# A change to a kernel

A Trainium2 kernel in raw Bass. Each change is traced through the code before it is run; then its result is given, and at the end why.

## The inputs

The reference program's inputs, by name, type and shape:

~~~text
x: float32 [4, 512, 256]
ctx_1024: float32 [4, 512, 256]
g_xattn: float32 [1]
g_ffn: float32 [1]
L0_xattn_Wq: float32 [256, 256]
L0_xattn_bq: float32 [256]
L0_xattn_Wk: float32 [256, 256]
L0_xattn_bk: float32 [256]
L0_xattn_Wv: float32 [256, 256]
L0_xattn_bv: float32 [256]
L0_xattn_Wf: float32 [16, 64]
L0_xattn_bf: float32 [64]
L0_xattn_Wo: float32 [256, 256]
L0_xattn_bo: float32 [256]
L0_ffn_index_b: int32 [512]
L0_ffn_index_t: int32 [512]
L0_ffn_sw1: float32 [128, 256]
L0_ffn_sb1: float32 [128]
L0_ffn_sw2: float32 [128, 256]
L0_ffn_sb2: float32 [128]
L0_ffn_sw3: float32 [256, 128]
L0_ffn_sb3: float32 [256]
L0_ffn_s_ln_g: float32 [128]
L0_ffn_s_ln_b: float32 [128]
L0_ffn_sg_w: float32 [1, 256]
L0_ffn_sg_b: float32 [1]
L0_ffn_eg_w: float32 [8, 256]
L0_ffn_eg_b: float32 [8]
L0_ffn_exp_bias: float32 [8]
L0_ffn_ew1: float32 [8, 128, 256]
L0_ffn_eb1: float32 [8, 128]
L0_ffn_ew2: float32 [8, 128, 256]
L0_ffn_eb2: float32 [8, 128]
L0_ffn_ew3: float32 [8, 256, 128]
L0_ffn_eb3: float32 [8, 256]
L0_ffn_sel_ln_g: float32 [128]
L0_ffn_sel_ln_b: float32 [128]
~~~

## The kernel

This version passes the check below. Parts that the changes do not touch are left out, as marked.

~~~python
from contextlib import ExitStack
import concourse.bass as bass
from concourse import mybir
P = 128
F32 = mybir.dt.float32
F32R = mybir.dt.float32r
BF16 = mybir.dt.bfloat16
I32 = mybir.dt.int32
U32 = mybir.dt.uint32
ALU = mybir.AluOpType
ACT = mybir.ActivationFunctionType
AX_X = mybir.AxisListType.X
LN_EPS = 1e-5
ATT_EPS = 1e-8
def flamingo_block(nc, x, ctx_t, w_q, w_k, w_v, w_o, w_f_diag, rows_a, rows_b, cols, sw12, sw3, w_gate, ew, eb, index,
                   ident, part_mask, out):
    NB, S, D = 4, 512, x.shape[1]
    N = NB * S
    T = S // P
    KD = D // P
# ... lines 21 to 23 left out
    H = sw3.shape[0]
    E = w_gate.shape[1] - 1
    EP = E // 2
    MT = index.shape[2]
    M = MT * P
    EC = ew.shape[1]
# ... lines 30 to 32 left out
    R_SB, R_GB, R_XB = 0, 2 * H + D, 2 * H + D + E + 1
# ... lines 34 to 36 left out
    def by_tile(a):
        return a.rearrange("(g p) d -> p g d", p=P)
    def by_k(a):
        return a.rearrange("(k p) n -> p k n", p=P)
    with ExitStack() as ctx:
        def sb(name, shape, dt=F32):
            return ctx.enter_context(nc.sbuf_tensor(name, shape, dt))
        def sb_split(name, shape):
            return sb(name + "_hi", shape, F32R), sb(name + "_lo", shape, F32R)
        def sem(name):
            return ctx.enter_context(nc.semaphore(name))
# ... lines 48 to 51 left out
        ew2 = sb_split("ews", [P, EC, 512])
# ... lines 53 to 55 left out
        pm_sb = sb("pm_sb", [P, part_mask.shape[1]])
        wg_sb = sb("wg_sb", [P, KD, E + 1])
        ident_sb = sb("ident_sb", [P, P])
        ident_bf = sb("ident_bf", [P, P], BF16)
        ones_sb = sb("ones_sb", [P, 2 * HD])
        ones3 = sb("ones3", [P, P], BF16)
        bias3 = sb("bias3", [P, 2 * H + D], BF16)
# ... lines 63 to 68 left out
        xs = sb("xs", [P, NB * T, D])
        x1 = xs
        ctx_sb = sb("ctx_sb", [P, KD, S])
        ctx2 = sb_split("ctx", [P, KD, S])
# ... lines 73 to 108 left out
        ebs = qf[:, 4:8, :]
        xgn, base, fin = xs[:, 0:4, :], xs[:, 4:8, :], xs[:, 8:12, :]
        acc_h, acc_y = xs[:, 12:16, :], ctx_sb[:].rearrange("p k (n d) -> p (k n) d", d=D)
        part_h = (x_cur[:], at[:].rearrange("p k (n d) -> p (k n) d", d=D))
        part_y = (xn[:], ew_st[:, 0:2, :].rearrange("p k (n d) -> p (k n) d", d=D))
# ... lines 114 to 116 left out
        zTm2 = tuple(a[:, 1, :].rearrange("p (i q) -> p i q", q=P) for a in aT2)
# ... lines 118 to 120 left out
        sidx = sb("sidx", [P, MT], U32)
# ... lines 122 to 140 left out
        stm = sb("stm", [P, MT, 6])
        mvm = sb("mvm", [P, MT, 2])
        vem = sb("vem", [P, MT])
# ... lines 144 to 155 stand in the diff
        consts_ready, tanh_ready, tbo_ready, bf_consts, parts = (
            sem(n) for n in ("consts_ready", "tanh_ready", "tbo_ready", "bf_consts", "parts"))
        st1_ready, mv1_ready, ve_ready = (sem(n) for n in ("st1_ready", "mv1_ready", "ve_ready"))
        x_cur_in, cur_ready, held, pool_held, act_held = (
            sem(n) for n in ("x_cur_in", "cur_ready", "held", "pool_held", "act_held"))
        (w_hi, w_lo, ctx0_hi, ctx_hi, ctx_ready, ew_hi, ew_lo, kT_hi, kT_ready, xnT_hi, xnT_ready, qT_hi, qT_ready,
# ... lines 162 to 169 stand in the diff
                             "qf_ready", "kvs_ready", "kvd_zero", "kvd_ready", "den_ready", "rden_ready", "at_ready",
                             "x1_ready"))
        st2_ready, mv2_ready = (sem(n) for n in ("st2_ready", "mv2_ready"))
        pe_h, pe_zt, pe_y = (sem(n) for n in ("pe_h", "pe_zt", "pe_y"))
        (sg_ready, hu_ready, hz_ready, st3_ready, mv3_ready, ve3_ready, rs3_ready,
         zn_ready, z_hi, zT_ready, sh_ready, yo_ready) = (
            sem(n) for n in ("sg_ready", "hu_ready", "hz_ready", "st3_ready",
                             "mv3_ready", "ve3_ready", "rs3_ready", "zn_ready", "z_hi", "zT_ready", "sh_ready",
                             "yo_ready"))
        idx_step, idx_ready, dve_g, rsg_ready, xgn_ready, pe_xgt, xgT_hi, xgT_ready, pe_gate, gate_added, sc_ready = (
            sem(n) for n in ("idx_step", "idx_ready", "dve_g", "rsg_ready", "xgn_ready", "pe_xgt", "xgT_hi", "xgT_ready",
                             "pe_gate", "gate_added", "sc_ready"))
        rank_ready, route_step, dif_ready, swt_ready, oh_ready, oh3_ready, pe_oht, ohT_ready, pe_eb, ebs_ready = (
            sem(n) for n in ("rank_ready", "route_step", "dif_ready", "swt_ready", "oh_ready", "oh3_ready", "pe_oht",
                             "ohT_ready", "pe_eb", "ebs_ready"))
        cw_ready, base_step = sem("cw_ready"), sem("base_step")
        (h_pick, h_two, h_half, y_pick, y_two, y_half, f_step) = (
            sem(n) for n in ("h_pick", "h_two", "h_half", "y_pick", "y_two", "y_half", "f_step"))
        h_sum, y_sum = sem("h_sum"), sem("y_sum")
        (pe_hm, h_part, hs_ready, sgm_ready, dve_m, ve_m_ready, rsm_ready, znm_ready, pe_ztm, zm_hi, zTm_ready,
         pe_ym, y_part, base_ready, fin_ready) = (
            sem(n) for n in ("pe_hm", "h_part", "hs_ready", "sgm_ready", "dve_m", "ve_m_ready", "rsm_ready", "znm_ready",
                             "pe_ztm", "zm_hi", "zTm_ready", "pe_ym", "y_part", "base_ready", "fin_ready"))
# ... lines 193 to 195 left out
        def row2(a, n):
            return rows2_sb[:, a:a + n]
        def col(a):
            return cols_sb[:, a:a + 1]
        def bc(a, n):
            return a.unsqueeze(1).to_broadcast([P, n, a.shape[1]])
        def bcl(a, n):
            return a.unsqueeze(2).to_broadcast([P, a.shape[1], n])
# ... lines 204 to 206 left out
        SPLITS = [(staged(n, w[0]), w, s_, v) for n, (w, s_, v) in enumerate(
            ((wk2, in_wk, 16), (wv2, in_wv, 16), (wq2, in_wq, 16), (wf2, in_wf, 16), (wo2, in_wo, 16),
             (sw12_2, in_ffn, 32), (sw3_2, in_ffn, 32)))]
        W_K, W_V, W_Q, W_F, W_O, W_SW12, W_SW3 = (n + 1 for n in range(7))
        @block.sync
        def _(sp):
# ... lines 213 to 219 stand in the diff
            sp.dma_start(rows_sb[:], rows_a.partition_broadcast(P)).then_inc(in_rows, 16)
            sp.dma_start(rows2_sb[:], rows_b.partition_broadcast(P)).then_inc(in_moe, 16)
            sp.dma_start(SPLITS[4][0], by_k(w_o)).then_inc(in_wo, 16)
            sp.dma_start(SPLITS[5][0], by_k(sw12)).then_inc(in_ffn, 16)
            sp.dma_start(SPLITS[6][0], sw3).then_inc(in_ffn, 16)
            for n in range(3):
                sp.dma_start(eb_st[n * E:n * E + E, :], eb).then_inc(in_moe, 16)
            sp.dma_start(xs[:, T:NB * T, :], xv[:, T:NB * T, :]).then_inc(in_x, 16)
            sp.dma_start(ew_st[:], ew[:, 0:ECB, :]).then_inc(in_ew, 16)
            sp.dma_start(wg_sb[:], by_k(w_gate)).then_inc(in_wg, 16)
            s1, s2, o = by_tile(scratch_x1), by_tile(scratch_sh), by_tile(out)
# ... lines 231 to 237 stand in the diff
            def store_x1(b):
                sp.wait_ge(x1_ready, 2 * b + 2)
                sp.dma_start(s1[:, bass.ds(b * T, T), :], x1[:, bass.ds(b * T, T), :]).then_inc(x1_stored, 16)
            sp.wait_ge(in_x, 16)
            load_cur(1)
            with sp.Fori(1, NB - 1) as b:
                load_batch(b)
                sp.wait_ge(xn_ready, 4 * b + 4)
# ... lines 246 to 248 left out
            with sp.Fori(0, NB - 1) as b:
                sp.wait_ge(xn_ready, 4 * b + 4 * NB)
                load_cur(b)
                store_x1(b + 1)
            sp.wait_ge(xn_ready, 8 * NB - 4)
            load_cur(NB - 1)
            with sp.Fori(0, NB) as b:
                sp.wait_ge(sh_ready, 2 * b + 4)
                sp.dma_start(s2[:, bass.ds(b * T, T), :], sh).then_inc(sh_stored, 16)
                sp.wait_ge(yo_ready, 2 * b + 4)
                sp.dma_start(o[:, bass.ds(b * T, T), :], yo).then_inc(out_stored, 16)
            sp.wait_ge(scattered, 16 * MT)
        @block.tensor
        def _(pe):
            def mm3(dst, lhs, rhs, start, stop):
                pe.matmul(dst, lhs[0], rhs[0], start=start, stop=False)
                pe.matmul(dst, lhs[1], rhs[0], start=False, stop=False)
                return pe.matmul(dst, lhs[0], rhs[1], start=False, stop=stop)
            def cut(pair, *at):
                return tuple(a[at] for a in pair)
            ALL = slice(None)
            def tok(t):
                return slice(t * P, (t + 1) * P)
            def transposes(src, dst, k, done):
                for t in range(T):
                    last = pe.transpose(dst[:, t * P:(t + 1) * P], src[:, t, k * P:(k + 1) * P], ident_sb[:])
                last.then_inc(done, 1)
            def rows_t(n, waits):
                pe.wait_ge(xn_ready, 4 * n + 4)
                for k in range(KD):
                    if waits:
                        pe.wait_ge(xnT_hi, 2 * n - 1 + k)
                    transposes(xn, bank[k], k, pe_xt)
            def out_proj(b, dsts):
                pe.wait_ge(aT_ready, 2 * b + 2)
                for n, dst in enumerate(dsts):
                    for t in (2 * n, 2 * n + 1):
                        for k in range(KD):
                            last = mm3(halves(dst)[:, t % 2, :], cut(aT2, ALL, k, tok(t)), cut(wo2, ALL, k),
                                       k == 0, k == KD - 1)
                    last.then_inc(pe_wo, 1)
            def query_features(b, p):
                if p < 4:
                    pe.wait_ge(kf_added, 8 * b + p + 5)
                else:
                    pe.wait_ge(qf_ready, 8 * b + p - 3)
                mm3(bank[2 + p % 4][:], cut(wf2, ALL, slice((p % PG) * P, (p % PG + 1) * P)), cut(qT2, ALL, p // PG),
                    True, True).then_inc(pe_qf, 1)
# ... lines 297 to 307 stand in the diff
                    pe.wait_ge(w_lo, W_V)
                for n in range(2):
                    pe.wait_ge(xnT_hi, 2 * b + 1 + n)
                    for t in (2 * n, 2 * n + 1):
                        for k in range(KD):
                            last = mm3(halves(bank[n])[:, t % 2, :], cut(ctx2, ALL, k, tok(t)), cut(wv2, ALL, k),
                                       k == 0, k == KD - 1)
                    last.then_inc(pe_v, 1)
                if first:
                    pe.wait_ge(w_lo, W_Q)
                pe.wait_ge(xnT_ready, 2 * b + 2)
                for m in range(KD):
                    pe.wait_ge(kT_hi, 2 * b + 1 + m)
                    for k in range(KD):
                        last = mm3(bank[6 + m][:], cut(wq2, ALL, k, tok(m)), cut(xnT2, ALL, k), k == 0, k == KD - 1)
                    last.then_inc(pe_q, 1)
                if first:
# ... lines 325 to 333 stand in the diff
                        pe.wait_ge(at_ready, 2 * b - 1 + j // 2)
                    t, c = j // 2, j % 2
                    mm3(bank[2 + j % 4][:], cut(kT2, ALL, c, tok(t)), cut(wf2, ALL), True, True).then_inc(pe_kf, 1)
# ... lines 337 to 341 left out
                if first:
# ... lines 343 to 352 left out
                for c in range(KD):
                    for g in range(PG):
                        p = PG * c + g
                        last = pe.matmul(quarters(bank[6])[32 * g:32 * g + 32, KD + c, :], ones_sb[:],
                                         kf_sum[:, P * p:P * (p + 1)], start=True, stop=True)
                last.then_inc(pe_kv, 1)
                query_features(b, 6)
                pe.wait_ge(kvs_ready, b + 1)
                for n in range(2 * KD):
                    last = pe.transpose(quarters(bank[6])[:, n, :], kvs[:, n, :], ident_sb[:])
                last.then_inc(pe_kvt, 1)
                query_features(b, 7)
                if not first:
# ... lines 366 to 378 stand in the diff
                attention(b, False)
            def bias(dst, at_):
                pe.matmul(dst, ones3[:], bias3[:, at_:at_ + 256], start=True, stop=False)
            def ffn_up(b, n):
                for t in (2 * n, 2 * n + 1):
                    dst = halves(bank[6 + n])[:, t % 2, :]
                    bias(dst, R_SB)
                    for k in range(KD):
                        last = mm3(dst, cut(xnT2, ALL, k, tok(t)), cut(sw12_2, ALL, k), False, k == KD - 1)
                last.then_inc(pe_h, 1)
# ... lines 389 to 393 left out
            def z_t(b):
                pe.wait_ge(zn_ready, 4 * b + 4)
                for t in range(T):
                    last = pe.transpose(bank[4][:, t * P:(t + 1) * P], zn[:, t, :], ident_sb[:])
                last.then_inc(pe_zt, 1)
            def ffn_down(b):
                pe.wait_ge(zT_ready, b + 1)
                pe.wait_ge(x1_ready, 2 * NB)
                for n in range(2):
                    pe.wait_ge(sh_ready, 2 * b + 1 + n)
                    pe.wait_ge(yo_ready, 2 * b + 1 + n)
                    for t in (2 * n, 2 * n + 1):
                        dst = halves(bank[2 + n])[:, t % 2, :]
                        bias(dst, R_SB + 2 * H)
                        last = mm3(dst, cut(zT2, ALL, tok(t)), cut(sw3_2, ALL), False, True)
                    last.then_inc(pe_y, 1)
            pe.wait_ge(w_lo, W_SW3)
            pe.wait_ge(bf_consts, 3)
# ... lines 412 to 430 left out
            pe.wait_ge(in_wg, 16)
            pe.wait_ge(hz_ready, 2 * NB)
            for t in range(MT):
                for k in range(KD):
                    last = pe.matmul(bank[7][:, t * (E + 1):(t + 1) * (E + 1)], full[:, k, t * P:(t + 1) * P],
                                     wg_sb[:, k, :], start=(k == 0), stop=(k == KD - 1))
            last.then_inc(pe_gate, 1)
            def expert_up(t, j):
                if t and j < 2:
                    pe.wait_ge(h_pick, 4 * (t - 1) + 2 * j + 2)
                elif t:
                    pe.wait_ge(h_part, 4 * (t - 1) + 2 * j - 2)
                for k in range(KD):
                    last = mm3(bank[j][:], cut(xgT2, ALL, k, tok(t)), cut(ew2, ALL, k * EP + j), k == 0, k == KD - 1)
                last.then_inc(pe_hm, 1)
            def expert_bias(t):
                if t:
                    pe.wait_ge(ebs_ready, t)
                pe.matmul(bank[7][:], ohT[:, t, :], eb3p[:], start=True, stop=True).then_inc(pe_eb, 1)
            def z_expert_t(t):
# ... lines 451 to 454 left out
                    pe.wait_ge(z_hi, NB)
                pe.transpose(bank[4][:, 0:P], znm[:, t % 2, :], ident_sb[:]).then_inc(pe_ztm, 1)
            def expert_down(t):
# ... lines 458 to 470 stand in the diff
            for j in range(2):
                expert_up(0, j)
            pe.wait_ge(oh3_ready, 1)
            bank7_bf = bank[7][:].bitcast(BF16)
            for t in range(MT):
                last = pe.transpose(bank7_bf[0:3 * E, t * P:(t + 1) * P], oh3[:, t, :, :].rearrange("p r e -> p (r e)"),
                                    ident_bf[:])
            last.then_inc(pe_oht, 1)
# ... lines 479 to 481 left out
            expert_bias(0)
            for j in range(2, EP):
                pe.wait_ge(yo_ready, 2 * NB + 1 + j - 2)
                expert_up(0, j)
                expert_bias(j - 1)
            expert_up(1, 0)
            expert_bias(MT - 1)
            for j in range(1, EP):
                expert_up(1, j)
            pe.wait_ge(ebs_ready, MT)
            for t in range(MT):
                z_expert_t(t)
                if t + 2 < MT:
                    for j in range(EP):
                        expert_up(t + 2, j)
# ... lines 497 to 503 stand in the diff
                st, w, s_, v = SPLITS[n]
                act.wait_ge(s_, v)
                act.activation(w[0][:], st, ACT.Copy).then_inc(w_hi, 1)
            def split_evac(dst, m, src, hi_sem, b=None):
                kw = {} if b is None else {"bias": b}
                f = ACT.Copy if b is None else ACT.Identity
# ... lines 510 to 517 stand in the diff
                for k in range(KD):
                    act.wait_ge(pe_xt, 2 * n + 1 + k)
                    act.wait_ge(low_taken, total + k)
                    split_evac(xnT2, k, bank[k], xnT_hi)
            def keys_evac(b, first):
                for m in range(KD):
                    act.wait_ge(pe_k, 2 * b + 1 + m)
                    if not first:
                        act.wait_ge(xnT_ready, 2 * b + 1 + m)
                    split_evac(kT2, m, bank[6 + m], kT_hi, col(C_BK + m))
            def output_hi(b, v_total):
                act.wait_ge(pe_v, v_total)
                act.sem_inc(act_held, 1)
                for c in range(KD):
                    act.wait_ge(at_ready, 2 * b + 1 + c)
                    act.activation(aT2[0][:, c, :], at[:, c, :], ACT.Copy).then_inc(aT_hi, 1)
            def expert_hi(b):
                act.wait_ge(in_ew, 16 * b + 16)
                act.sem_inc(act_held, 1)
                for n in range(ECB):
                    act.activation(ew2[0][:, b * ECB + n, :], ew_st[:, n, :], ACT.Copy).then_inc(ew_hi, 1)
            def attention(b, first):
                if first:
                    act.wait_ge(in_rows, 16)
                    act.activation(tanh_g[:], row(R_GX, 2), ACT.Tanh).then_inc(tanh_ready, 1)
                    act.wait_ge(in_cols, 16)
# ... lines 544 to 547 left out
                else:
                    keys_evac(b, first)
                    output_hi(b - 1, 2 * b + 2)
                for m in range(KD):
                    act.wait_ge(pe_q, 2 * b + 1 + m)
                    if first:
# ... lines 554 to 561 left out
                for p in range(PAIRS):
                    if p == 2:
                        expert_hi(b)
                    if p == 6:
                        act.wait_ge(pe_kv, b + 1)
                        act.activation(kvs[:], quarters(bank[6]), ACT.Copy).then_inc(kvs_ready, 1)
                    act.wait_ge(pe_qf, 8 * b + p + 1)
                    if first and p == 0:
                        act.wait_ge(w_lo, W_SW3)
# ... lines 571 to 577 stand in the diff
            attention(0, True)
            with act.Fori(1, NB) as b:
                attention(b, False)
            def rows_hi(n):
                for k in range(KD):
                    act.wait_ge(pe_xt, 2 * n + 1 + k)
                    act.activation(xnT2[0][:, k, :], bank[k][:], ACT.Copy).then_inc(xnT_hi, 1)
            def gate_sigmoid(b, n, first=False):
                act.wait_ge(pe_h, 2 * b + 1 + n)
                if not first:
                    act.wait_ge(hz_ready, 2 * b)
                act.activation(sg[:, 2 * n:2 * n + 2, :], halves(bank[6 + n])[:, :, 0:H], ACT.Sigmoid).then_inc(sg_ready, 1)
# ... lines 590 to 593 left out
            def shared_evac(b):
                for n in range(2):
                    act.wait_ge(pe_y, 2 * b + 1 + n)
                    act.wait_ge(sh_stored, 16 * b + 16)
                    act.activation(sh[:, 2 * n:2 * n + 2, :], halves(bank[2 + n]), ACT.Copy).then_inc(sh_ready, 1)
# ... lines 599 to 611 left out
            for k in range(KD):
                act.wait_ge(pe_xgt, k + 1)
                act.activation(full[:, k, :], bank[k][:], ACT.Copy)
                act.activation(xgT2[0][:, k, :], bank[k][:], ACT.Copy).then_inc(xgT_hi, 1)
# ... lines 616 to 620 left out
            act.activation(ohT[:], bank[7][:].bitcast(BF16)[0:3 * E, 0:MT * P].rearrange("p (t q) -> p t q", t=MT),
                           ACT.Copy).then_inc(ohT_ready, 1)
# ... lines 623 to 626 left out
            def pick(t, banks, made, dst, free, done):
                if t >= 2:
                    act.wait_ge(free, t - 1)
                for j in range(2):
                    act.wait_ge(made, EP * t + j + 1)
                    for par in range(2):
                        act.activation(dst[t % 2][:, 2 * j + par, :], halves(banks(j))[:, par, :], ACT.Copy,
                                       scale=oh[:, t, 2 * j + par:2 * j + par + 1]).then_inc(done, 1)
# ... lines 635 to 641 stand in the diff
            def expert_gate(t):
                act.wait_ge(hs_ready, t + 1)
                act.activation(sgm[:, t % 2, :], acc_h[:, 2 * (t % 2), 0:H], ACT.Sigmoid).then_inc(sgm_ready, 1)
            def expert_z(t):
                act.wait_ge(pe_ztm, t + 1)
                if t >= 2:
                    act.wait_ge(zTm_ready, t - 1)
                    act.wait_ge(pe_ym, EP * (t - 1))
# ... lines 650 to 658 stand in the diff
            expert_z(0)
            for t in range(1, MT):
                expert_gate(t)
# ... lines 662 to 667 left out
        def _(dve):
            def low(dst, whole, hi, done):
                return dve.tensor_tensor(dst, whole, hi.bitcast(F32), ALU.subtract).then_inc(done, 1)
            def stats(src, st, mv, n, st_sem, mv_sem, total, by_register):
                for t in range(n):
                    last = dve.bn_stats(st[:, t, :], src(t))
                last.then_inc(st_sem, 1)
                aggregate(st, mv, n, st_sem, mv_sem, total, total, by_register)
            def aggregate(st, mv, n, st_sem, mv_sem, st_total, mv_total, by_register):
# ... lines 677 to 679 left out
                for t in range(n):
                    last = dve.bn_aggr(mv[:, t, :], st[:, t, :])
                last.then_inc(mv_sem, 1)
                dve.wait_ge(mv_sem, mv_total)
            def weight_lo(n):
                st, w, s_, v = SPLITS[n]
                dve.wait_ge(w_hi, n + 1)
                low(w[1][:], st, w[0][:], w_lo)
            def x_stats(b):
                stats(lambda t: xs[:, T * b + t, :], st1[:, T * b:T * b + T, :], mv1[:, T * b:T * b + T, :], T,
                      st1_ready, mv1_ready, b + 1, False)
                dve.tensor_scalar(ve[:, T * b:T * b + T], mv1[:, T * b:T * b + T, 1], LN_EPS, None, ALU.add)\
                   .then_inc(ve_ready, 1)
                dve.tensor_scalar(nm[:, T * b:T * b + T], mv1[:, T * b:T * b + T, 0], -1.0, None, ALU.mult)\
                   .then_inc(ve_ready, 1)
            def bf16_parts(whole, dst, m1, m2, count):
                for n, m in enumerate((m1, m2)):
                    dve.tensor_copy(dst, whole).then_inc(parts, 1)
                    dve.wait_ge(parts, count + 2 * n + 1)
                    dve.scalar_tensor_tensor(whole, dst, m, whole, ALU.mult, ALU.add).then_inc(parts, 1)
                    dve.wait_ge(parts, count + 2 * n + 2)
                dve.tensor_copy(dst, whole).then_inc(parts, 1)
            dve.sem_inc(yo_ready, 2)
            dve.sem_inc(out_stored, 16)
# ... lines 704 to 706 left out
            dve.memset(att_eps[:], ATT_EPS).then_inc(bf_consts, 1)
            step = [0]
            def link(sem_, ins):
# ... lines 710 to 715 stand in the diff
                link(idx_step, dve.tensor_copy(v, idx_i[:, n, :]))
                link(idx_step, dve.tensor_scalar(neg, v, 0.0, float(size), ALU.is_lt, ALU.mult))
                link(idx_step, dve.tensor_tensor(v, v, neg, ALU.add))
# ... lines 719 to 721 left out
            link(idx_step, dve.scalar_tensor_tensor(idf[:, 6, :], idf[:, 0, :], float(S), idf[:, 1, :], ALU.mult, ALU.add))
            link(idx_step, dve.tensor_copy(gidx[:], idf[:, 6, :]))
            link(idx_step, dve.tensor_tensor(idf[:, 7, :], idf[:, 4, :], idf[:, 5, :], ALU.mult))
            link(idx_step, dve.tensor_scalar(idf[:, 7, :], idf[:, 7, :], -float(N), float(N), ALU.mult, ALU.add))
            link(idx_step, dve.tensor_tensor(idf[:, 6, :], idf[:, 6, :], idf[:, 7, :], ALU.add))
# ... lines 727 to 745 stand in the diff
            dve.wait_ge(tanh_ready, 1)
            dve.tensor_scalar(tbo[:], row(R_BO, D), tanh_g[:, 0:1], None, ALU.mult).then_inc(tbo_ready, 1)
            dve.wait_ge(in_rows, 16)
            dve.wait_ge(kvd_zero, 1)
            def output_lo(b):
                for c in range(KD):
                    dve.wait_ge(aT_hi, 2 * b + c + 1)
                    low(aT2[1][:, c, :], at[:, c, :], aT2[0][:, c, :], aT_ready)
            def residual(b, srcs):
                for n, src in enumerate(srcs):
                    dve.wait_ge(xb_ready, b + 1)
                    dve.wait_ge(pe_wo, 2 * b + 1 + n)
                    rows = bass.ds(b * T + 2 * n, 2)
                    dve.scalar_tensor_tensor(x1[:, rows, :], halves(src), tanh_g[:, 0:1], xs[:, rows, :], ALU.mult, ALU.add)\
                       .then_inc(x1_ready, 1)
            def x1_stats(b):
# ... lines 762 to 764 left out
                rows = bass.ds(b * T + NB * T, T)
# ... lines 766 to 768 left out
            def attention(b, first):
                for n in range(2):
                    dve.wait_ge(pe_v, 2 * b + 1 + n)
                    dve.tensor_tensor(vv[:, 2 * n:2 * n + 2, :], halves(bank[n]), bc(row(R_BV, D), 2), ALU.add)\
# ... lines 773 to 780 stand in the diff
                                      ALU.add).then_inc(kf_added, 1)
                if first:
                    dve.wait_ge(in_x, 16)
                    for n in range(1, NB):
                        x_stats(n)
                else:
                    x1_stats(b - 1)
                for n in range(ECB):
                    dve.wait_ge(ew_hi, b * ECB + n + 1)
                    low(ew2[1][:, b * ECB + n, :], ew_st[:, n, :], ew2[0][:, b * ECB + n, :], ew_lo)
                dve.wait_ge(pe_kvt, b + 1)
# ... lines 792 to 794 left out
                    dve.tensor_copy(dst[64 * a:64 * a + 64, :, HD * a:HD * a + HD],
                                    src[64 * a:64 * a + 64, :, HD * a:HD * a + HD]).then_inc(kvd_ready, 1)
                for c in range(KD):
# ... lines 798 to 803 stand in the diff
                attention(b, False)
            output_lo(NB - 1)
            def swiglu(b):
                for n in range(2):
                    dve.wait_ge(sg_ready, 2 * b + 1 + n)
                    two = slice(2 * n, 2 * n + 2)
                    dve.tensor_tensor(hu[:, two, :], halves(bank[6 + n])[:, :, 0:H], sg[:, two, :], ALU.mult)\
                       .then_inc(hu_ready, 1)
                for n in range(2):
                    two = slice(2 * n, 2 * n + 2)
                    dve.wait_ge(hu_ready, 2 * b + 1 + n)
                    dve.tensor_tensor(hz[:, two, :], halves(bank[6 + n])[:, :, H:2 * H], hu[:, two, :], ALU.mult)\
# ... lines 816 to 822 left out
            def swiglu_norm(b, first):
                dve.wait_ge(rs3_ready, b + 1)
                dve.wait_ge(ve3_ready, 2 * b + 2)
                if not first:
# ... lines 827 to 834 left out
            def shared_out(b):
                for n in range(2):
                    dve.wait_ge(sh_ready, 2 * b + 3 + n)
                    dve.wait_ge(out_stored, 16 * b + 16)
                    dve.scalar_tensor_tensor(yo[:, 2 * n:2 * n + 2, :], halves(bank[2 + n]), tanh_g[:, 1:2],
                                             x1[:, bass.ds(b * T + 2 * n, 2), :], ALU.mult, ALU.add).then_inc(yo_ready, 1)
# ... lines 841 to 854 left out
            for t in range(MT):
                last = dve.bn_stats(stg[:, t, :], xg[:, t, :])
            link(dve_g, last)
            for t in range(MT):
                last = dve.bn_aggr(mvg[:, t, :], stg[:, t, :])
# ... lines 860 to 864 left out
            for t in range(MT):
                last = dve.tensor_scalar(xgn[:, t, :], xg[:, t, :], nmg[:, t:t + 1], rsg[:, t:t + 1], ALU.add, ALU.mult)
            last.then_inc(xgn_ready, 1)
# ... lines 868 to 873 left out
            dve.tensor_tensor(lg[:], bank[7][:, 0:MT * (E + 1)].rearrange("p (t e) -> p t e", t=MT),
                              bc(row2(R_GB, E + 1), MT), ALU.add).then_inc(gate_added, 1)
# ... lines 876 to 885 left out
            for r in range(3):
                last = dve.tensor_copy(oh3[:, :, r, :], oh[:])
            last.then_inc(oh3_ready, 1)
# ... lines 889 to 894 left out
            def select(t, banks, made, start, acc, done, rest, rest_half, total_sem):
                for j in (2, 3):
                    dve.wait_ge(made, EP * t + j + 1)
                    for par in range(2):
                        src, slot = halves(banks(j))[:, par, :], acc[:, 2 * (t % 2) + par, :]
                        w = oh[:, t, 2 * j + par:2 * j + par + 1]
                        if j == 3:
                            dve.wait_ge(done, 4 * t + par + 1)
                            ins = dve.scalar_tensor_tensor(slot, src, w, slot, ALU.mult, ALU.add)
                        elif par:
                            ins = dve.tensor_scalar(slot, src, w, None, ALU.mult)
                        else:
                            ins = dve.scalar_tensor_tensor(slot, src, w, start, ALU.mult, ALU.add)
                        ins.then_inc(done, 1)
                dve.wait_ge(done, 4 * t + 4)
                even, odd = acc[:, 2 * (t % 2), :], acc[:, 2 * (t % 2) + 1, :]
                dve.tensor_tensor(odd, even, odd, ALU.add).then_inc(total_sem, 1)
                dve.wait_ge(total_sem, t + 1)
                dve.wait_ge(rest_half, t + 1)
                return dve.tensor_tensor(even, odd, rest[t % 2][:, 0, :], ALU.add)
            step[0] = 0
            def expert_hidden(t):
                i, even = t % 2, acc_h[:, 2 * (t % 2), :]
                dve.wait_ge(ebs_ready, t + 1)
                select(t, lambda j: bank[j], pe_hm, ebs[:, t, 0:2 * H], acc_h, h_part, part_h, h_half, h_sum)\
# ... lines 920 to 922 left out
                link(dve_m, dve.tensor_tensor(hum[:, i, :], even[:, 0:H], sgm[:, i, :], ALU.mult))
                link(dve_m, dve.tensor_tensor(hzm[:, i, :], even[:, H:2 * H], hum[:, i, :], ALU.mult))
# ... lines 925 to 928 left out
            def expert_norm(t):
                i = t % 2
                dve.wait_ge(rsm_ready, t + 1)
                if t >= 2:
                    dve.wait_ge(pe_ztm, t - 1)
# ... lines 934 to 940 stand in the diff
                dve.scalar_tensor_tensor(fin[:, t, :], acc_y[:, 2 * (t % 2), :], cw[:, 0, t:t + 1], base[:, t, :],
# ... lines 942 to 950 stand in the diff
        def _(pool):
            pool.dma_start(idx_i[:], index).then_inc(in_idx, 16)
            pool.dma_start(cols_sb[:], cols).then_inc(in_cols, 16)
            pool.dma_start(ident_sb[:], ident).then_inc(in_id, 16)
            pool.dma_start(pm_sb[:], part_mask).then_inc(in_pm, 16)
            def norm_prepare(n):
                pool.wait_ge(ve_ready, 2 * n + 2)
                pool.sem_inc(pool_held, 1)
                rows = bass.ds(n * T, T)
                pool.tensor_tensor(rs_cur[:], ve[:, rows], neg_half[:, 0:T], ALU.pow).then_inc(cur_ready, 1)
                pool.tensor_tensor(nm_cur[:], nm[:, rows], ones_sb[:, 0:T], ALU.mult).then_inc(cur_ready, 1)
            def norm_rows(n, src):
                pool.wait_ge(cur_ready, 2 * n + 2)
                if src is x_cur:
                    pool.wait_ge(x_cur_in, 16 * n)
                    pool.wait_ge(pe_xt, 2 * n)
# ... lines 967 to 972 left out
            def low(pair, m, b, hi_sem, done):
                pool.wait_ge(hi_sem, 2 * b + 1 + m)
                pool.tensor_tensor(pair[1][:, m, :], full[:, m, :], pair[0][:, m, :].bitcast(F32), ALU.subtract)\
                    .then_inc(done, 1)
            def attention(b, first):
                if first:
                    pool.wait_ge(consts_ready, 2)
# ... lines 980 to 986 stand in the diff
                    pool.wait_ge(ctx_hi, b)
                    pool.tensor_tensor(ctx2[1][:], ctx_sb[:], ctx2[0][:].bitcast(F32), ALU.subtract).then_inc(ctx_ready, 1)
                order = ((kT2, kT_hi, kT_ready), (xnT2, xnT_hi, xnT_ready))
                for pair, hi_sem, done in (*(order if first else order[::-1]), (qT2, qT_hi, qT_ready)):
                    for m in range(KD):
                        low(pair, m, b, hi_sem, done)
                rows = bass.ds(b * T, T)
                if not first:
                    pool.tensor_tensor(xs[:, rows, :], xs[:, rows, :], bc(tbo[:], T), ALU.add).then_inc(xb_ready, 1)
# ... lines 996 to 1003 left out
                if first:
                    norm_prepare(1)
                norm_rows(b + 1, x_cur)
                if first:
                    pool.wait_ge(tbo_ready, 1)
                    pool.tensor_tensor(xs[:, rows, :], xs[:, rows, :], bc(tbo[:], T), ALU.add).then_inc(xb_ready, 1)
# ... lines 1010 to 1048 left out
            def z_expert_low(t):
                pool.wait_ge(zm_hi, t + 1)
                pool.tensor_tensor(zTm2[1][:, t % 2, :], zfm[:, t % 2, :], zTm2[0][:, t % 2, :].bitcast(F32),
                                   ALU.subtract).then_inc(zTm_ready, 1)
# ... lines 1053 to 1058 left out
            def half_hidden(t):
                half(t, part_h, h_pick, h_two, h_half)
            def half_down(t):
                half(t, part_y, y_pick, y_two, y_half)
            def base_rows(t):
                if t == 0:
                    pool.wait_ge(cw_ready, 1)
                    pool.wait_ge(shg_in, 16 * MT)
                pool.tensor_scalar(base[:, t, :], shg[:, t, :], cw[:, 1, t:t + 1], 0.0, ALU.mult, ALU.add)\
# ... lines 1068 to 1073 stand in the diff
                pool.indirect_dma_start(shg[:, t, :], None, scratch_sh, bass.IndirectOffsetOnAxis(ap=gidx[:, t:t + 1], axis=0))\
                    .then_inc(shg_in, 16)
            expert_scale(0)
            half_hidden(1)
            z_expert_low(0)
            for t in range(1, MT):
                expert_scale(t)
# ... lines 1081 to 1095 stand in the diff
    import concourse.bacc as bacc
    from concourse.bass_utils import run_bass_kernel_spmd as run
    a = {k.replace("L0_xattn_", "").replace("L0_ffn_", ""): np.asarray(v) for k, v in inputs.items()}
    f32 = np.float32
    NB, S, D = a["x"].shape
    HD, FD = a["Wf"].shape
    E, H = a["eb1"].shape
# ... lines 1103 to 1108 left out
    cols = np.stack([a["bq"][:P], a["bq"][P:], a["bk"][:P], a["bk"][P:], np.tile(a["bf"], 2), a["s_ln_g"],
                     a["s_ln_b"], a["sel_ln_g"], a["sel_ln_b"]], axis=1)
    up = np.concatenate([a["ew1"], a["ew2"]], axis=1).transpose(2, 0, 1).reshape(2, P, E // 2, 4 * H)
    up = up.transpose(1, 0, 2, 3).reshape(P, E, 4 * H)
    down = a["ew3"].transpose(2, 0, 1).reshape(P, E // 2, 2 * D)
    part = np.arange(P)
    part_mask = np.stack([part < 3, -1 * (part >= 1), -1 * (part >= 2), -1 * (part >= E), -1 * (part >= 2 * E)],
                         axis=1).astype(f32)
    arrays = {
        "x": a["x"].reshape(NB * S, D),
# ... lines 1119 to 1137 left out
~~~

## The check

Each version is built for the chip and then run in the instruction-level simulator with its race detector on. The run must end, and the outputs must be finite and agree with the reference within bounds. A version can fail by a data race, a semaphore race, a deadlock, NaN or inf, wrong values, a read of memory that it has not written, or a refusal by the build. The simulator fills memory that was never written with NaN and refuses most reads of bytes that still belong to an earlier tile.

## Change 1, to the kernel above

~~~diff
--- before.py
+++ after.py
@@ -144,12 +144,14 @@
         nmm = sb("nmm", [P, MT])
         rsm = sb("rsm", [P, MT])
         bank = [ctx.enter_context(nc.psum_tensor(f"bank{i}", [P, 512], F32)) for i in range(8)]
+        down_bank = [bank[n] for n in (5, 6, 7, 5, 6, 7, 5, 6, 0, 1, 2, 3, 5, 6, 7, 0)]
+        down_before = [max((v for v in range(u) if down_bank[v] is down_bank[u]), default=None) for u in range(16)]
         def halves(b):
             return b[:].rearrange("p (t d) -> p t d", t=2)
         def quarters(b):
             return b[:].rearrange("p (t d) -> p t d", t=4)
-        in_wk, in_ctx, in_pm, in_wv, in_x0, in_x, in_cols, in_rows, in_id, in_wq, in_wf, in_wo, in_ffn, in_moe, in_wg, in_idx, in_ew = (
-            sem(n) for n in ("in_wk", "in_ctx", "in_pm", "in_wv", "in_x0", "in_x", "in_cols", "in_rows", "in_id", "in_wq",
+        in_wk, in_ctx_a, in_ctx_b, in_ctx, in_pm, in_wv, in_x0, in_x, in_cols, in_rows, in_id, in_wq, in_wf, in_wo, in_ffn, in_moe, in_wg, in_idx, in_ew = (
+            sem(n) for n in ("in_wk", "in_ctx_a", "in_ctx_b", "in_ctx", "in_pm", "in_wv", "in_x0", "in_x", "in_cols", "in_rows", "in_id", "in_wq",
                              "in_wf", "in_wo", "in_ffn", "in_moe", "in_wg", "in_idx", "in_ew"))
         x1_stored, sh_stored, out_stored, xg_in, shg_in, scattered = (
             sem(n) for n in ("x1_stored", "sh_stored", "out_stored", "xg_in", "shg_in", "scattered"))
@@ -162,8 +164,8 @@
          aT_hi, aT_ready) = (
             sem(n) for n in ("w_hi", "w_lo", "ctx0_hi", "ctx_hi", "ctx_ready", "ew_hi", "ew_lo", "kT_hi", "kT_ready",
                              "xnT_hi", "xnT_ready", "qT_hi", "qT_ready", "aT_hi", "aT_ready"))
-        pe_k, pe_v, pe_xt, pe_q, pe_kf, pe_qf, pe_kv, pe_kvt, pe_nd, pe_wo = (
-            sem(n) for n in ("pe_k", "pe_v", "pe_xt", "pe_q", "pe_kf", "pe_qf", "pe_kv", "pe_kvt", "pe_nd", "pe_wo"))
+        pe_k, pe_v, pe_xt, pe_q, pe_kf, pe_qf, pe_kv, pe_kvt, pe_den, pe_num, pe_wo = (
+            sem(n) for n in ("pe_k", "pe_v", "pe_xt", "pe_q", "pe_kf", "pe_qf", "pe_kv", "pe_kvt", "pe_den", "pe_num", "pe_wo"))
         (xn_ready, xb_ready, v_ready, kf_added, kf_ready, kfs_part, kfs_ready, qf_ready, kvs_ready, kvd_zero, kvd_ready,
          den_ready, rden_ready, at_ready, x1_ready) = (
             sem(n) for n in ("xn_ready", "xb_ready", "v_ready", "kf_added", "kf_ready", "kfs_part", "kfs_ready",
@@ -213,7 +215,9 @@
             ctx_v = by_k(ctx_t)
             xv = by_tile(x)
             sp.dma_start(SPLITS[0][0], by_k(w_k)).then_inc(in_wk, 16)
-            sp.dma_start(ctx_sb[:], ctx_v[:, :, 0:S]).then_inc(in_ctx, 16)
+            for k in range(KD):
+                sp.dma_start(ctx_sb[:, k, :], ctx_v[:, k, 0:S]).then_inc((in_ctx_a, in_ctx_b)[k], 16)
+            sp.dma_start(xs[:, 0:T, :], xv[:, 0:T, :]).then_inc(in_x0, 16)
             for n in range(1, 4):
                 src = (w_v, w_q, w_f_diag)[n - 1]
                 sp.dma_start(SPLITS[n][0], src if n == 3 else by_k(src)).then_inc(SPLITS[n][2], 16)
@@ -231,7 +235,7 @@
             def load_cur(b):
                 sp.dma_start(x_cur[:], xs[:, bass.ds(b * T, T), :]).then_inc(x_cur_in, 16)
             def load_batch(b):
-                sp.wait_ge(ctx_ready, b)
+                sp.wait_ge(ctx_ready, b + 1)
                 sp.dma_start(ctx_sb[:], ctx_v[:, :, bass.ds(b * S, S)]).then_inc(in_ctx, 16)
                 sp.wait_ge(ew_lo, ECB * b)
                 sp.dma_start(ew_st[:], ew[:, bass.ds(b * ECB, ECB), :]).then_inc(in_ew, 16)
@@ -297,11 +301,15 @@
             def attention(b, first):
                 if first:
                     pe.wait_ge(w_lo, W_K)
-                pe.wait_ge(ctx_ready, b + 1)
-                for m in range(KD):
-                    for k in range(KD):
+                if not first:
+                    pe.wait_ge(ctx_ready, b + 2)
+                for k in range(KD):
+                    if first:
+                        pe.wait_ge(ctx_ready, k + 1)
+                    for m in range(KD):
                         last = mm3(bank[6 + m][:], cut(wk2, ALL, k, tok(m)), cut(ctx2, ALL, k), k == 0, k == KD - 1)
-                    last.then_inc(pe_k, 1)
+                        if k == KD - 1:
+                            last.then_inc(pe_k, 1)
                 if first:
                     pe.wait_ge(in_id, 16)
                     rows_t(0, False)
@@ -325,9 +333,10 @@
                     pe.wait_ge(w_lo, W_F)
                 else:
                     pe.wait_ge(v_ready, 2 * b + 2)
-                    out_proj(b - 1, (bank[0], bank[1]))
                 pe.wait_ge(kT_ready, 2 * b + 2)
                 for j in range(2 * T):
+                    if not first and j == 2:
+                        out_proj(b - 1, (bank[0], bank[1]))
                     if j >= 4:
                         pe.wait_ge(kf_added, 8 * b + j - 3)
                     elif not first and j % 2 == 0:
@@ -366,13 +375,14 @@
                     pe.wait_ge(x1_ready, 2 * b)
                 rows_t(b + 1, False)
                 pe.wait_ge(kvd_ready, 2 * b + 2)
-                for c in range(KD):
-                    pe.wait_ge(qf_ready, 8 * b + 6 + 2 * c)
-                    for n in range(2):
+                for n in (1, 0):
+                    for c in range(KD):
+                        if n:
+                            pe.wait_ge(qf_ready, 8 * b + 6 + 2 * c)
                         for g in range(PG):
                             last = pe.matmul(bank[2 + 2 * c + n][32 * g:32 * g + 32, :], kvd[:, KD * n + c, g, :],
                                              qf[:, PG * c + g, :], start=True, stop=True)
-                    last.then_inc(pe_nd, 1)
+                        last.then_inc(pe_den if n else pe_num, 1)
             attention(0, True)
             pe.wait_ge(w_lo, W_O)
             with pe.Fori(1, NB) as b:
@@ -458,13 +468,16 @@
                 pe.wait_ge(zTm_ready, t + 1)
                 for j in range(EP):
                     u = EP * t + j
-                    if u >= 3:
-                        before, jb = (u - 3) // EP, (u - 3) % EP
+                    if down_before[u] is not None:
+                        before, jb = down_before[u] // EP, down_before[u] % EP
                         if jb < 2:
                             pe.wait_ge(y_pick, 4 * before + 2 * jb + 2)
                         else:
                             pe.wait_ge(y_part, 4 * before + 2 * jb - 2)
-                    mm3(bank[5 + u % 3][:], cut(zTm2, ALL, t % 2), cut(ew2, ALL, KD * EP + j), True, True)\
+                    elif t and j == 0:
+                        pe.wait_ge(h_pick, 4 * MT)
+                        pe.wait_ge(h_part, 4 * MT)
+                    mm3(down_bank[u][:], cut(zTm2, ALL, t % 2), cut(ew2, ALL, KD * EP + j), True, True)\
                         .then_inc(pe_ym, 1)
             pe.wait_ge(xgT_ready, KD)
             pe.wait_ge(ew_lo, EC)
@@ -497,7 +510,6 @@
                 expert_down(t)
         @block.scalar
         def _(act):
-            act.dma_start(xs[:, 0:T, :], by_tile(x)[:, 0:T, :]).then_inc(in_x0, 16)
             act.sem_inc(sh_ready, 2)
             act.sem_inc(sh_stored, 16)
             def weight_hi(n):
@@ -510,8 +522,9 @@
                 act.activation(dst[0][:, m, :], src[:], f, **kw)
                 act.activation(full[:, m, :], src[:], f, **kw).then_inc(hi_sem, 1)
             weight_hi(0)
-            act.wait_ge(in_ctx, 16)
-            act.activation(ctx2[0][:], ctx_sb[:], ACT.Copy).then_inc(ctx0_hi, 1)
+            for k in range(KD):
+                act.wait_ge((in_ctx_a, in_ctx_b)[k], 16)
+                act.activation(ctx2[0][:, k, :], ctx_sb[:, k, :], ACT.Copy).then_inc(ctx0_hi, 1)
             for n in range(1, 4):
                 weight_hi(n)
             def rows_evac(n, low_taken, total):
@@ -571,7 +584,7 @@
                     act.activation(qf[:, p, :], bank[2 + p % 4][:], ACT.Relu, bias=col(C_BF)).then_inc(qf_ready, 1)
                 rows_evac(b + 1, qT_ready, 2 * b + 1)
                 for c in range(KD):
-                    act.wait_ge(pe_nd, 2 * b + c + 1)
+                    act.wait_ge(pe_den, 2 * b + c + 1)
                     if first and c == 0:
                         act.wait_ge(bf_consts, 1)
                     act.activation(at[:, c, :], bank[3 + 2 * c][:], ACT.Identity, bias=att_eps[:]).then_inc(den_ready, 1)
@@ -635,7 +648,7 @@
             def pick_hidden(t):
                 pick(t, lambda j: bank[j], pe_hm, part_h, hs_ready, h_pick)
             def pick_down(t):
-                pick(t, lambda j: bank[5 + (EP * t + j) % 3], pe_ym, part_y, fin_ready, y_pick)
+                pick(t, lambda j: down_bank[EP * t + j], pe_ym, part_y, fin_ready, y_pick)
             def expert_bias(t):
                 act.wait_ge(pe_eb, t + 1)
                 act.activation(ebs[:, t, :], bank[7][:], ACT.Copy).then_inc(ebs_ready, 1)
@@ -650,9 +663,10 @@
                 act.activation(zfm[:, t % 2, :], bank[4][:, 0:P], ACT.Identity, bias=col(C_EB), scale=col(C_EG))
                 act.activation(zTm2[0][:, t % 2, :], bank[4][:, 0:P], ACT.Identity, bias=col(C_EB), scale=col(C_EG))\
                    .then_inc(zm_hi, 1)
+            expert_bias(0)
             act.wait_ge(oh_ready, 1)
             pick_hidden(0)
-            for t in range(MT):
+            for t in range(1, MT):
                 expert_bias(t)
             expert_gate(0)
             pick_hidden(1)
@@ -710,6 +724,20 @@
                 step[0] += 1
                 ins.then_inc(sem_, 1)
                 dve.wait_ge(sem_, step[0])
+            weight_lo(0)
+            for k in range(KD):
+                dve.wait_ge(ctx0_hi, k + 1)
+                low(ctx2[1][:, k, :], ctx_sb[:, k, :], ctx2[0][:, k, :], ctx_ready)
+            dve.wait_ge(in_x0, 16)
+            x_stats(0)
+            for n in range(1, 4):
+                weight_lo(n)
+            dve.wait_ge(in_id, 16)
+            dve.tensor_copy(ident_bf[:], ident_sb[:]).then_inc(bf_consts, 1)
+            dve.wait_ge(in_pm, 16)
+            dve.tensor_copy(ones3[:], pm_sb[:, 0:1].to_broadcast([P, P])).then_inc(bf_consts, 1)
+            dve.wait_ge(in_moe, 64)
+            bf16_parts(row2(R_SB, 2 * H + D), bias3[:], pm_sb[:, 1:2], pm_sb[:, 2:3], 0)
             dve.wait_ge(in_idx, 16)
             for n, size in ((0, NB), (1, S)):
                 v, neg = idf[:, n, :], idf[:, 2 + n, :]
@@ -727,19 +755,6 @@
             dve.tensor_copy(sidx[:], idf[:, 6, :]).then_inc(idx_ready, 1)
             for e in range(E):
                 dve.memset(rank_w[:, :, e], float(E - e)).then_inc(rank_ready, 1)
-            weight_lo(0)
-            dve.wait_ge(ctx0_hi, 1)
-            low(ctx2[1][:], ctx_sb[:], ctx2[0][:], ctx_ready)
-            dve.wait_ge(in_x0, 16)
-            x_stats(0)
-            for n in range(1, 4):
-                weight_lo(n)
-            dve.wait_ge(in_id, 16)
-            dve.tensor_copy(ident_bf[:], ident_sb[:]).then_inc(bf_consts, 1)
-            dve.wait_ge(in_pm, 16)
-            dve.tensor_copy(ones3[:], pm_sb[:, 0:1].to_broadcast([P, P])).then_inc(bf_consts, 1)
-            dve.wait_ge(in_moe, 64)
-            bf16_parts(row2(R_SB, 2 * H + D), bias3[:], pm_sb[:, 1:2], pm_sb[:, 2:3], 0)
             for n in range(4, 7):
                 weight_lo(n)
             bf16_parts(eb_st[:], eb3p[:], pm_sb[0:3 * E, 3:4], pm_sb[0:3 * E, 4:5], 5)
@@ -773,8 +788,9 @@
                        .then_inc(v_ready, 1)
                 if not first:
                     output_lo(b - 1)
-                    residual(b - 1, (bank[0], bank[1]))
                 for j in range(2 * T):
+                    if not first and j == 2:
+                        residual(b - 1, (bank[0], bank[1]))
                     dve.wait_ge(pe_kf, 8 * b + j + 1)
                     dve.tensor_tensor(kf[:, j // 2, (j % 2) * 512:(j % 2) * 512 + 512].rearrange("p (h f) -> p h f", f=FD),
                                       bank[2 + j % 4][:].rearrange("p (h f) -> p h f", f=FD), bc(row(R_BF, FD), 8),
@@ -798,6 +814,7 @@
                     dve.wait_ge(den_ready, 2 * b + c + 1)
                     dve.reciprocal(at[:, c, :], at[:, c, :]).then_inc(rden_ready, 1)
                     dve.wait_ge(rden_ready, 2 * b + c + 1)
+                    dve.wait_ge(pe_num, 2 * b + c + 1)
                     dve.tensor_tensor(at[:, c, :], bank[2 + 2 * c][:], at[:, c, :], ALU.mult).then_inc(at_ready, 1)
             attention(0, True)
             with dve.Fori(1, NB) as b:
@@ -934,7 +951,7 @@
                 dve.tensor_scalar(znm[:, i, :], hzm[:, i, :], nmm[:, t:t + 1], rsm[:, t:t + 1], ALU.add, ALU.mult)\
                    .then_inc(znm_ready, 1)
             def combine(t):
-                select(t, lambda j: bank[5 + (EP * t + j) % 3], pe_ym, ebs[:, t, 2 * H:2 * H + D], acc_y, y_part,
+                select(t, lambda j: down_bank[EP * t + j], pe_ym, ebs[:, t, 2 * H:2 * H + D], acc_y, y_part,
                        part_y, y_half, y_sum).then_inc(f_step, 1)
                 dve.wait_ge(f_step, t + 1)
                 dve.wait_ge(base_ready, t + 1)
@@ -942,9 +959,10 @@
                                          ALU.mult, ALU.add).then_inc(fin_ready, 1)
             for t in range(MT):
                 expert_hidden(t)
-                if t >= 2:
-                    combine(t - 2)
+                if t == 2:
+                    combine(0)
                 expert_norm(t)
+            combine(1)
             combine(MT - 2)
             combine(MT - 1)
         @block.gpsimd
@@ -980,7 +998,7 @@
                     norm_prepare(0)
                     norm_rows(0, xs)
                 else:
-                    pool.wait_ge(in_ctx, 16 * b + 16)
+                    pool.wait_ge(in_ctx, 16 * b)
                     pool.wait_ge(pe_kf, 8 * b - 7)
                     pool.sem_inc(pool_held, 1)
                     pool.tensor_scalar(ctx2[0][:], ctx_sb[:], 1.0, 0.0, ALU.mult, ALU.add).then_inc(ctx_hi, 1)
@@ -1068,6 +1086,12 @@
                     .then_inc(base_step, 1)
                 pool.wait_ge(base_step, t + 1)
                 pool.tensor_tensor(base[:, t, :], base[:, t, :], xg[:, t, :], ALU.add).then_inc(base_ready, 1)
+            def scatter(t):
+                pool.wait_ge(fin_ready, t + 1)
+                if t == 0:
+                    pool.wait_ge(out_stored, 16 * NB + 16)
+                pool.indirect_dma_start(out, bass.IndirectOffsetOnAxis(ap=sidx[:, t:t + 1], axis=0), fin[:, t, :], None,
+                                        bounds_check=N - 1, oob_is_err=False).then_inc(scattered, 16)
             half_hidden(0)
             pool.wait_ge(sh_stored, 16 * NB + 16)
             for t in range(MT):
@@ -1081,15 +1105,13 @@
                 if t + 1 < MT:
                     half_hidden(t + 1)
                 base_rows(t - 1)
+                z_expert_low(t)
                 half_down(t - 1)
-                z_expert_low(t)
             base_rows(MT - 1)
+            for t in range(MT - 1):
+                scatter(t)
             half_down(MT - 1)
-            pool.wait_ge(out_stored, 16 * NB + 16)
-            for t in range(MT):
-                pool.wait_ge(fin_ready, t + 1)
-                pool.indirect_dma_start(out, bass.IndirectOffsetOnAxis(ap=sidx[:, t:t + 1], axis=0), fin[:, t, :], None,
-                                        bounds_check=N - 1, oob_is_err=False).then_inc(scattered, 16)
+            scatter(MT - 1)
             pool.wait_ge(scattered, 16 * MT)
 def kernel(**inputs):
     import numpy as np
~~~

### Trace

**1. Hunks in order.**
- Setup: `down_bank`, a 16-entry bank table, and `down_before`, the last earlier user of each bank.
- Semaphores: `in_ctx_a`/`in_ctx_b` are added; `pe_nd` becomes `pe_den` and `pe_num`.
- SP: the first context load is split per k, `xs[:, 0:T]` moves here from ACT, and `load_batch` waits `ctx_ready, b + 1`.
- PE keys: k outer, m inner, over banks 6 and 7.
- PE and DVE: `out_proj` and `residual` move to j == 2.
- PE attention end: n = 1 (banks 3, 5), then n = 0 (banks 2, 4).
- `expert_down`: bank table and new waits.
- ACT: split `ctx2[0]` copy, `pe_den`, `pick_down` bank, earlier `expert_bias(0)`.
- DVE: weight, context and constant block before the index block; `pe_num` wait; `combine(1)` after `expert_norm(3)`.
- Pool: `in_ctx, 16 * b`, `z_expert_low` before `half_down`, scatters partly before `half_down(3)`.

**2. Context counts.** Does any total slip? DVE raises `ctx_ready` twice (k = 0, 1), Pool once per later batch. After batch 0 it is 2. PE at b=1 waits 3, which is Pool's first; at b=3 it waits 5, the total. SP `load_batch(1)` waits 2, so both DVE subtractions have read `ctx_sb`, and each followed the matching ACT copy through `ctx0_hi, k + 1`. `load_batch(2)` waits 3. The first load no longer raises `in_ctx`, so Pool at b=1 waits 16, the first batch load. Pool cannot add early: its load follows SP's wait for 2. The increments on `ctx_ready` are therefore ordered.

**3. First-batch halves.** PE waits `ctx_ready, 1`, then reads k=0 of both `ctx2` parts while DVE and ACT work on k=1, which is different bytes. Each half load has its own semaphore, so 16 means landed, which is the Trainium skill's rule (DMA page) of one semaphore per in-flight transfer.

**4. Key accumulation.** Are two open groups a problem? Bank 6 takes k=0 with start, then bank 7 likewise, then each its k=1. The PSUM page of the Trainium skill says a first matmul clears bits only in its own bank, so both sums survive. `pe_k` rises once per m, at k = 1, two per batch as before.

**5. xs load.** DVE waits `in_x0` before `x_stats(0)`. Pool's norm follows through `ve_ready` and `cur_ready`. Changing the queue leaves that chain intact.

**6. DVE block move.** It now waits `in_id`, `in_pm`, and `in_moe, 64` (rows_b plus three eb loads, all issued by SP with no prior wait among the printed lines). `w_hi` 1 to 4 come from ACT, which waits only on loads and does not need the index block. `parts` still runs 0 to 5 and then from 5; `bf_consts` still counts `att_eps` first. `idx_step` keeps its own counter. No cycle appears.

**7. out_proj at j == 2.** For b=1: PE waits `v_ready, 4`, so banks 0 and 1 are drained; j=0 waits `at_ready, 1`, covering banks 2 and 3 of the previous batch; j=1 follows; then `out_proj(0)` waits `aT_ready, 2`. DVE issues `output_lo(0)` before its own j=0, so that value arrives without needing PE's j=2. DVE takes kf 0 and 1, then `residual` on `pe_wo` 1 and 2, then j=2. Both engines keep the same order. The wait at PE's j=2, `at_ready, 2`, is already met. Banks 0 and 1 are reused by `rows_t(b + 1)` only after `x1_ready, 2 * b`. `kf_added` for j=4 is 8b+1, raised before the residual. Neither a cycle nor an overlap remains here.

**8. Denominator first.** Is a bank written before its query feature is drained? n=1, c=0 writes bank 3, last read for p=5; `qf_ready, 8b+6` covers it. c=1 writes bank 5 (p=7) after 8b+8. n=0 writes 2 and 4 (p=4, 6), later in PE order. ACT reads 3 and 5 on `pe_den`; DVE reads 2 and 4 after `pe_num, 2b+c+1`. PE meanwhile writes other banks. No printed line still names `pe_nd`; lines left out cannot be inspected.

**9. Down banks.** For u = 0..7 the table equals 5 + u % 3, and the waits match the old ones: u=3 `y_pick` 2, u=4 `y_pick` 4, u=5 `y_part` 2, u=6 `y_part` 4, u=7 `y_pick` 6. u=8..11 use banks 0 to 3. u=8 has no earlier user, t=2, j=0, so it waits `h_pick, 16` and `h_part, 16`, which cover all reads of banks 0 to 3; u=9..11 inherit this by program order. u=12 (bank 5, before 6) waits `y_part` 6; u=13 (bank 6, before 7) `y_part` 8; u=14 (bank 7, before 5) `y_pick` 8; u=15 (bank 0, before 8) `y_pick` 10. Each covers its reader: jb 0 and 1 are ACT's, 2 and 3 DVE's. Both readers index the same table.

**10. Can those waits lock?** `h_part` 16 comes from `expert_hidden(3)`, behind `combine(0)` and `expert_norm(2)`. It needs `pe_hm` 16, from `expert_up(3)` in PE's t=1 trip, before `expert_down(1)`. `combine(0)` needs `y_half` 1: Pool's t=1 trip does `z_expert_low(1)` first, which needs `zm_hi` 2, from `expert_norm(1)`, ahead of `combine(0)`. Pool t=3: `z_expert_low(3)` needs `expert_norm(3)`, which no longer stands behind `combine(1)`; then `half_down(2)`. `combine(1)` needs `half_down(1)`, in Pool's t=2 trip. u=12 waits on `combine(1)`, which needs only `pe_ym` 8 and earlier. ACT's loop body is partly left out; `pick_hidden(3)` must come before any wait on `expert_down(2)`, and that cannot be read here.

**11. Slots.** `part_y` slot reuse is held by `fin_ready, t - 1`; `pick_down(3)` waits 2, from `combine(1)`. `acc_y` slots alternate in DVE order. `znm` slot 1 waits `pe_ztm, 2`.

**12. Scatters.** `scatter(0..2)` wait `fin_ready` 1 to 3; `combine(2)` needs `half_down(2)`, already issued. `combine(3)` needs `half_down(3)`, and only `scatter(3)` stands behind that. `out_stored, 16 * NB + 16` is 80: DVE's 16 plus four stores, waited before the first scatter.

**13. expert_bias(0).** `pe_eb` 1 comes after the one-hot transposes on PE and needs nothing from `pick_hidden(0)`; this frees bank 7 earlier.

**14. Weighing.** No printed line yields a fault. The riskiest new access is u=8..11 in banks 0 to 3, closed by `pe.wait_ge(h_part, 4 * MT)` with its `h_pick` partner. Residual risk is the hidden ACT loop order and unseen users of the renamed or recounted semaphores. The forecast is a pass.

Verdict before the run: it passes the check (chance of passing: 85 in 100).

### Result

The version passed the check.

## Why change 1 passed

A near version failed with a semaphore race:

~~~text
SemaphoreRace: Activation (I-1145) waits for semaphore $101 in_ctx0 >= 16, which can be met by SP (I-53) (incremented it to 16) and also by SP (I-54) (incremented it to 32): on hardware the wait may pass after either.
~~~

From that version to this one:

~~~diff
--- before.py
+++ after.py
@@ -151,6 +151,6 @@
         def quarters(b):
             return b[:].rearrange("p (t d) -> p t d", t=4)
-        in_wk, in_ctx0, in_ctx, in_pm, in_wv, in_x0, in_x, in_cols, in_rows, in_id, in_wq, in_wf, in_wo, in_ffn, in_moe, in_wg, in_idx, in_ew = (
-            sem(n) for n in ("in_wk", "in_ctx0", "in_ctx", "in_pm", "in_wv", "in_x0", "in_x", "in_cols", "in_rows", "in_id", "in_wq",
+        in_wk, in_ctx_a, in_ctx_b, in_ctx, in_pm, in_wv, in_x0, in_x, in_cols, in_rows, in_id, in_wq, in_wf, in_wo, in_ffn, in_moe, in_wg, in_idx, in_ew = (
+            sem(n) for n in ("in_wk", "in_ctx_a", "in_ctx_b", "in_ctx", "in_pm", "in_wv", "in_x0", "in_x", "in_cols", "in_rows", "in_id", "in_wq",
                              "in_wf", "in_wo", "in_ffn", "in_moe", "in_wg", "in_idx", "in_ew"))
         x1_stored, sh_stored, out_stored, xg_in, shg_in, scattered = (
@@ -217,5 +217,5 @@
             sp.dma_start(SPLITS[0][0], by_k(w_k)).then_inc(in_wk, 16)
             for k in range(KD):
-                sp.dma_start(ctx_sb[:, k, :], ctx_v[:, k, 0:S]).then_inc(in_ctx0, 16)
+                sp.dma_start(ctx_sb[:, k, :], ctx_v[:, k, 0:S]).then_inc((in_ctx_a, in_ctx_b)[k], 16)
             sp.dma_start(xs[:, 0:T, :], xv[:, 0:T, :]).then_inc(in_x0, 16)
             for n in range(1, 4):
@@ -524,5 +524,5 @@
             weight_hi(0)
             for k in range(KD):
-                act.wait_ge(in_ctx0, 16 * k + 16)
+                act.wait_ge((in_ctx_a, in_ctx_b)[k], 16)
                 act.activation(ctx2[0][:, k, :], ctx_sb[:, k, :], ACT.Copy).then_inc(ctx0_hi, 1)
             for n in range(1, 4):
~~~

The split of the first context load is where this could most easily have broken. SP issues both halves with no wait between them, and ACT must copy each half only after that half has landed. The passing version raises `(in_ctx_a, in_ctx_b)[k]`, and ACT waits for 16 on the same one, so only the matching load can meet each wait.

The near version raised a single `in_ctx0` for both loads, and ACT waited `16 * k + 16`. The message says a wait for 16 can be met by SP's I-53 or by I-54. That wait is the k=0 one, since `16 * k + 16` is 16 only for k=0.

The deciding rule is in the message and in the Trainium skill's DMA page. A DMA's 16 is made up of completions from up to 16 engines that finish independently. With two DMAs in flight on one semaphore, the later one's early increments can fill the earlier one's count, so ACT could copy a half that has not fully landed. The page asks for one semaphore per in-flight slot.

The kernel before the change loaded the whole of `ctx_sb` with one DMA, so its first wait on `in_ctx` for 16 had one source. The next increment came from `load_batch(1)`, behind `sp.wait_ge(ctx_ready, b)`, which DVE raised only after ACT's copy.

The trace in hindsight. The forecast was right. Step 3 decided it: "Each half load has its own semaphore". That is the exact difference from the near version.

Step 10 has a false phrase: `combine(1)` "needs only `pe_ym` 8 and earlier". It also waits `y_half` 2 and `base_ready` 2, and on DVE it stands behind `expert_norm(3)`. The `y_part` 6 that u=12 needs comes before the `y_half` wait, so the no-deadlock conclusion stands. The bank waits of step 9 recount correctly.

Step 10 left the ACT loop order open, and step 13 rested on left-out lines between the one-hot transposes and `expert_bias(0)`. Step 8 left unseen uses of `pe_nd` open. The pass settles these for the simulator; it shows nothing about a chip.

To carry over. When one load is split into several DMAs issued without a wait between them and a consumer waits for each piece, check that each piece in flight has its own semaphore rather than a higher count on a shared one.
